# A change to a kernel

A Trainium2 kernel in raw Bass. Each change is traced through the code before it is run; then its result is given, and at the end why.

## The inputs

The reference program's inputs, by name, type and shape:

~~~text
x: float32 [2, 1024, 256]
cond_1024: float32 [2, 256]
mask_BxS_bf1: bool [2, 1024]
L0_cond_norm_g: float32 [256]
L0_cond_norm_b: float32 [256]
L0_cond_Wq: float32 [256, 256]
L0_cond_bq: float32 [256]
L0_cond_Wk: float32 [256, 256]
L0_cond_bk: float32 [256]
L0_cond_Wv: float32 [256, 256]
L0_cond_bv: float32 [256]
L0_cond_emb_W: float32 [256, 512]
L0_cond_emb_b: float32 [512]
L0_cond_sn_g: float32 [256]
L0_cond_sn_b: float32 [256]
L0_cond_out_W: float32 [256, 256]
L0_cond_out_b: float32 [256]
L1_cond_ln_g: float32 [256]
L1_cond_ln_b: float32 [256]
L1_cond_Wg: float32 [256, 256]
L1_cond_bg: float32 [256]
L1_cond_Wb: float32 [256, 256]
L1_cond_bb: float32 [256]
L1_cond_Wqkv: float32 [768, 256]
L1_cond_bqkv: float32 [768]
L1_cond_Wp: float32 [256, 256]
L1_cond_bp: float32 [256]
L1_cond_W1: float32 [1024, 256]
L1_cond_b1: float32 [1024]
L1_cond_W2: float32 [256, 1024]
L1_cond_b2: float32 [256]
L2_cond_norm1_w: float32 [256]
L2_cond_film1_w: float32 [256, 512]
L2_cond_film1_b: float32 [512]
L2_cond_q_w: float32 [256, 256]
L2_cond_q_b: float32 [256]
L2_cond_k_w: float32 [256, 256]
L2_cond_k_b: float32 [256]
L2_cond_v_w: float32 [256, 256]
L2_cond_v_b: float32 [256]
L2_cond_proj_w: float32 [256, 256]
L2_cond_proj_b: float32 [256]
L2_cond_norm2_w: float32 [256]
L2_cond_film2_w: float32 [256, 512]
L2_cond_film2_b: float32 [512]
L2_cond_mlp_w1: float32 [256, 1024]
L2_cond_mlp_b1: float32 [1024]
L2_cond_mlp_w2: float32 [1024, 256]
L2_cond_mlp_b2: float32 [256]
L3_cond_wq: float32 [256, 256]
L3_cond_bq: float32 [256]
L3_cond_wk: float32 [256, 256]
L3_cond_bk: float32 [256]
L3_cond_wv: float32 [256, 256]
L3_cond_bv: float32 [256]
L3_cond_wo: float32 [256, 256]
L3_cond_bo: float32 [256]
L3_cond_ln1_g: float32 [256]
L3_cond_ln1_b: float32 [256]
L3_cond_ada1_w: float32 [256, 512]
L3_cond_ada1_b: float32 [512]
L3_cond_ln2_g: float32 [256]
L3_cond_ln2_b: float32 [256]
L3_cond_ada2_w: float32 [256, 512]
L3_cond_ada2_b: float32 [512]
L3_cond_ff_w1: float32 [256, 1024]
L3_cond_ff_b1: float32 [1024]
L3_cond_ff_w2: float32 [1024, 256]
L3_cond_ff_b2: float32 [256]
~~~

## The kernel

This version passes the check below. Parts that the changes do not touch are left out, as marked.

~~~python
from contextlib import ExitStack
import numpy as np
import concourse.bass as bass
from concourse import mybir
F32 = mybir.dt.float32
F32R = mybir.dt.float32r
BF16 = mybir.dt.bfloat16
U8 = mybir.dt.uint8
ACT = mybir.ActivationFunctionType
ALU = mybir.AluOpType
AX = mybir.AxisListType
P = 128
B = 2
T = 1024
D = 256
H = 16
HD = D // H
NH = B * H
CC = D // P
NT = B * T // P
TT = T // P
CW = 512
NC = B * T // CW
CT = CW // P
CPB = T // CW
FF = 4 * D
FC = FF // P
PARTS = 3
Q_PARTS = (0, 0, 0, 1, 1, 2)
# ... lines 30 to 52 left out
ROWS = ["bq0", "bv0", "ob0", "gate0", "gate1", "bv1", "bp1", "bg1", "bb1", "lng1", "lnb1",
        "bv2", "bp2", "b22", "bv3", "bo3", "b23"]
ROW = {n: i for i, n in enumerate(ROWS)}
EARLY_ROWS = 5
def build(nc, ins, out):
    ctx = ExitStack()
    with ctx:
# ... lines 60 to 68 left out
        S = Sems()
# ... lines 70 to 98 left out
        def at(name, stage, value):
            stages, per_stage = COUNTS[name]
            return S[name], value + stages.index(stage) * per_stage
        X = sb("X", [P, NT, D])
# ... lines 103 to 108 left out
        wA, wA_r = sb_r("wA", [P, 4, CC, D])
# ... lines 110 to 112 left out
        rows = sb("rows", [P, len(ROWS), D])
# ... lines 114 to 128 left out
        mx = sb("mx", [P, 4, 8])
        zeros8 = sb("zeros8", [P, 8])
        msplit = sb("msplit", [P, 4, 16], BF16)
# ... lines 132 to 162 left out
        Vh = arena[:, 2 * Q4:3 * Q4].rearrange("p (i d k) -> p i d k", i=NH, d=HD)
# ... lines 164 to 168 left out
        V2 = arena[:, 2 * Q4:3 * Q4].rearrange("p (n d) -> p n d", d=D)
        PT4 = arena[:, 3 * Q4:].rearrange("p (k q) -> p k q", k=TT)
        V2_r = arena_r[:, 2 * Q4:3 * Q4].rearrange("p (n d) -> p n d", d=D)
        V2_high = hT_r[:, :, :, :, :].rearrange("p s l k t -> p (s l k t)").rearrange("p (n d) -> p n d", d=D)
        PT4_r = arena_r[:, 3 * Q4:].rearrange("p (k q) -> p k q", k=TT)
        PT4_high = [x.rearrange("p (k q) -> p k q", k=TT // 2)
                    for x in (aux_r[:, 2 * CC * CW:], split_r[:, 0:TT // 2 * CW])]
        P2 = work[:, :, :].rearrange("p (s h) t -> p s (h t)", s=2)
        G = arena[:, :].rearrange("p (s l f t) -> p s l f t", s=2, l=2, f=FC)
        G_r = arena_r[:, :].rearrange("p (s l f t) -> p s l f t", s=2, l=2, f=FC)
        wM1_r = wM_r[:, 0:4, :].rearrange("p a b -> p (a b)").rearrange("p (k n) -> p k n", k=CC)
        wM2_r = wM_r[:, 4:8, :].rearrange("p a b -> p (a b)").rearrange("p (f d) -> p f d", f=FC)
        wM1_high = work_r[:, :, :].rearrange("p a b -> p (a b)").rearrange("p (k n) -> p k n", k=CC)
        wM2_high = split_r[:, 0:FC * D].rearrange("p (f d) -> p f d", f=FC)
        QKV_W = 3 * CC * D
        w_high = {"l0": split_r[:, 2 * B * D:2 * B * D + QKV_W].rearrange("p (w k n) -> p w k n", w=3, k=CC),
                  "l1": wM_r[:, :, :].rearrange("p a b -> p (a b)")[:, 0:QKV_W].rearrange("p (w k n) -> p w k n", w=3, k=CC),
                  "l2": split_r[:, 0:QKV_W].rearrange("p (w k n) -> p w k n", w=3, k=CC)}
        w_low = {"l0": wA_r, "l1": wB_r, "l2": wA_r, "l3": wB_r}
# ... lines 188 to 190 left out
        wM1 = wM[:, 0:4, :].rearrange("p a b -> p (a b)").rearrange("p (k n) -> p k n", k=CC)
        wM2 = wM[:, 4:8, :].rearrange("p a b -> p (a b)").rearrange("p (f d) -> p f d", f=FC)
        PQK = nc.dram_tensor("pqk", (2, NH, HD, PARTS, T), BF16, kind="Internal").ap()
        OD = nc.dram_tensor("od", (NH, 2 * HD, T), F32, kind="Internal").ap()
        RD = nc.dram_tensor("rd", (NH, T), F32, kind="Internal").ap()
        MD = nc.dram_tensor("md", (NH, T), BF16, kind="Internal").ap()
        PS = ctx.enter_context(nc.psum_tensor("PS", [P, 8, CW], F32))
# ... lines 198 to 203 left out
        ready = {
            "l0_in": lambda e, c: e.wait_ge(S[f"x_{c}"], 16),
            "l0_out": lambda e, c: e.wait_ge(S["l0_y"], 2 * c + 2),
            "l1": lambda e, c: e.wait_ge(*at("x", "l0", 2 * c + 2)),
            "l1_post": lambda e, c: e.wait_ge(*at("x", "l1a", 2 * c + 2)),
            "l2_attn": lambda e, c: e.wait_ge(S["x_l1"], c + 1),
            "l2_mlp": lambda e, c: e.wait_ge(*at("x", "l2a", 2 * c + 2)),
            "l3_attn": lambda e, c: e.wait_ge(*at("x", "l2m", 2 * c + 2)),
            "l3_mlp": lambda e, c: e.wait_ge(*at("x", "l3a", 2 * c + 2)),
        }
        NORM_CHUNKS = [(n, c) for n in NORMS[:3] for c in range(NC)]
        NORM_CHUNKS += [(n, c) for b in range(B) for n in ("l1_post", "l2_attn") for c in range(b * CPB, (b + 1) * CPB)]
# ... lines 216 to 218 left out
        RMS = {"l2_attn": True, "l2_mlp": True}
        def norm_stats(dve, site, src, c):
            ready[site](dve, c)
            for k in range(CT):
                n = CT * c + k
                nc.vector.bn_stats(stats[:, n, :], src[:, n, :]).then_inc(S["stats"], 1)
# ... lines 225 to 229 left out
            if site in RMS:
                sl = slice(CT * c, CT * c + CT)
                dve.wait_ge(S["moments"], nth(site, c))
                nc.vector.tensor_tensor(ve[:, sl], mv[:, sl, 0], mv[:, sl, 0], ALU.mult).then_inc(S["msq"], 1)
                r = 2 * (NC * (site == "l2_mlp") + c)
                dve.wait_ge(S["msq"], r + 1)
                nc.vector.tensor_tensor(mv[:, sl, 1], mv[:, sl, 1], ve[:, sl], ALU.add).then_inc(S["msq"], 1)
        def norm_rstd(pool, site, c):
            sl = slice(CT * c, CT * c + CT)
            if site in RMS:
                pool.wait_ge(S["msq"], 2 * (NC * (site == "l2_mlp") + c) + 2)
            else:
                pool.wait_ge(S["moments"], nth(site, c))
            nc.gpsimd.tensor_scalar(ve[:, sl], mv[:, sl, 1], 1e-6 if site in RMS else 1e-5, None,
                                    ALU.add).then_inc(S["var_eps"], 1)
            pool.wait_ge(S["var_eps"], nth(site, c))
            nc.gpsimd.tensor_tensor(rstd[:, sl], ve[:, sl], mhalf[:, sl], ALU.pow).then_inc(S["rstd"], 1)
        def norm_apply(dve, site, src, c):
            dve.wait_ge(S["rstd"], nth(site, c))
            if c >= 2:
                site2 = "l2_attn" if site == "l1_post" else site
                dve.wait_ge(*at("transposed", site2, 2 * (c - 1)))
            for k in range(CT):
                n = CT * c + k
                if site in RMS:
                    last = nc.vector.tensor_scalar(xh[:, c % 2, k, :], src[:, n, :], rstd[:, n:n + 1],
                                                   None, ALU.mult)
                else:
                    last = nc.vector.tensor_scalar(xh[:, c % 2, k, :], src[:, n, :], mv[:, n, 0:1],
                                                   rstd[:, n:n + 1], ALU.subtract, ALU.mult)
            last.then_inc(S["xh"], 1)
        def norm_ahead(dve, site, src, c):
            norm_stats(dve, site, src, c)
            if 1 <= c < 3:
                norm_apply(dve, site, src, c - 1)
        def norm_rest(dve, site, src, c):
            if 2 <= c < NC:
                norm_apply(dve, site, src, c)
# ... lines 268 to 276 left out
        def norm_modulate(act, site, c, func=ACT.Identity):
            b = c // CPB
            i = AB[site]
            for m in range(CC):
                act.wait_ge(*at("transposed", site, 2 * c + m + 1))
                dst = [hT[:, c % 2, 1, m, :]]
                if site in SPLIT_SITES:
                    dst.append(hT_r[:, c % 2, 0, m, :])
                for d in dst:
# ... lines 286 to 288 left out
        def norm_low(pool, site, c):
            for m in range(CC):
                pool.wait_ge(*at("h", site, 2 * c + m + 1))
                nc.gpsimd.tensor_tensor(hT_r[:, c % 2, 1, m, :], hT[:, c % 2, 1, m, :],
                                        hT_r[:, c % 2, 0, m, :].bitcast(F32), ALU.subtract).then_inc(S["h_low"], 1)
# ... lines 294 to 308 left out
        def qkv_w(L, j, k, m=None):
            sl = slice(0, D) if m is None else slice(m * P, (m + 1) * P)
            high = l3_high[j] if L == "l3" else w_high[L][:, j]
            return [high[:, k, sl], w_low[L][:, j, k, sl]]
        def split_weights(pool, raw, high, low, done):
            nc.gpsimd.tensor_copy(high, raw).then_inc(S["w_high"], 1)
            w_split[0] += 1
            pool.wait_ge(S["w_high"], w_split[0])
            nc.gpsimd.tensor_tensor(low, raw, high.bitcast(F32), ALU.subtract).then_inc(done, 1)
        w_split = [0]
        def add_rows(pool, site, row):
            for c in range(NC):
                add_row(pool, site, c, row)
        def add_row(pool, site, c, row):
            pool.wait_ge(S["xh"], nth(site, c))
            bias = row(c // CPB)
            nc.gpsimd.tensor_tensor(X[:, CT * c:CT * c + CT, :], X[:, CT * c:CT * c + CT, :],
                                    bias[:, None, :].to_broadcast([P, CT, D]),
                                    ALU.add).then_inc(S["pre"], 1)
        def norms(pool, site, row=None):
            for c in range(2):
                norm_rstd(pool, site, c)
            for c in range(NC):
                norm_low(pool, site, c)
                if c + 2 < NC:
                    norm_rstd(pool, site, c + 2)
# ... lines 335 to 343 stand in the diff
        def add_to_x(dve, name, c, b0):
            dve.wait_ge(*at("pre", name, c + 1))
            for p in range(2):
                n = CT * c + 2 * p
                dve.wait_ge(*at("out", name, 2 * c + p + 1))
                nc.vector.tensor_tensor(X[:, n:n + 2, :], banks2t(b0 + p), X[:, n:n + 2, :],
                                        ALU.add).then_inc(S["x"], 1)
        def project_tiles(pe, name, c, b0, lhs, w, wait_bank=True):
            nk = len(w)
# ... lines 353 to 360 left out
        def sp_loads(sp):
# ... lines 362 to 365 left out
            sp.dma_start(wA[:, 0:4], ins["w_l0"].rearrange("w (k p) n -> p w k n", p=P)).then_inc(S["w_l0"], 16)
# ... lines 367 to 369 left out
            sp.dma_start(rows[:, EARLY_ROWS:, :], ins["rows"][EARLY_ROWS:].partition_broadcast(P)
# ... lines 371 to 378 left out
        def sp_loads_later(sp):
            sp.wait_ge(*at("x", "l0", 2 * NC))
            sp.dma_start(wA[:, 0:4], ins["w_l2"].rearrange("w (k p) n -> p w k n", p=P)).then_inc(S["w_l2"], 16)
            sp.wait_ge(*at("vp", "l1", 2 * NC))
            sp.dma_start(wM1, ins["w_m2a"].rearrange("(k p) n -> p k n", p=P)).then_inc(S["w_m2"], 16)
            sp.dma_start(wM2, ins["w_m2b"].rearrange("(k p) n -> p k n", p=P)).then_inc(S["w_m2"], 16)
        def act_loads(act):
# ... lines 386 to 389 left out
            act.dma_start(rows[:, 0:EARLY_ROWS, :], ins["rows"][0:EARLY_ROWS].partition_broadcast(P)
                          ).then_inc(S["rows"], 16)
# ... lines 392 to 410 left out
        def dve_cond(dve):
            nc.vector.memset(mhalf[:, :], -0.5)
            nc.vector.memset(zeros8[:, :], 0.0)
# ... lines 414 to 421 left out
        def dve_cond2(dve):
            dve.wait_ge(S["mask_u8"], 32)
            for q in (0, 32):
                nc.vector.tensor_scalar(maskf[q:q + 1, :], masku[q:q + 1, :], 1.0, 3e38, ALU.subtract,
# ... lines 426 to 431 left out
            nc.vector.tensor_tensor(mods[:, :, :], PS[:, 5, 0:4 * NS * B].rearrange("p (i b) -> p i b", b=B),
                                    cols[:, 0:4 * NS, None].to_broadcast([P, 4 * NS, B]), ALU.add).then_inc(S["mod"], 1)
            dve.wait_ge(S["mod"], 1)
            m4 = mods[:, :, :].rearrange("p (s h c) b -> p s h c b", s=NS, h=2)
            nc.vector.tensor_scalar(modg[:, :], m4[:, :, 0], 1.0, None, ALU.add).then_inc(S["mod"], 1)
# ... lines 437 to 445 left out
            for b in range(B):
                nc.vector.tensor_tensor(ab[:, 0:4, 1, :, b], ab[:, 0:4, 1, :, b], m4[:, 0:4, 1, :, b], ALU.add)
# ... lines 448 to 451 left out
            for b in range(B):
                r = rows[:, ROW["bg1"]:ROW["bb1"] + 1, :]
                nc.vector.tensor_tensor(abrow[:, b], banks2t(6 + b), r, ALU.add).then_inc(S["abrow"], 1)
                dve.wait_ge(S["abrow"], 3 * b + 1)
                nc.vector.tensor_tensor(xh[:, 1, b, :], abrow[:, b, 0], rows[:, ROW["lnb1"], :], ALU.mult).then_inc(S["abrow"], 1)
                dve.wait_ge(S["abrow"], 3 * b + 2)
                nc.vector.tensor_tensor(abrow[:, b, 0], abrow[:, b, 0], rows[:, ROW["lng1"], :], ALU.mult)
                nc.vector.tensor_tensor(abrow[:, b, 1], abrow[:, b, 1], xh[:, 1, b, :], ALU.add).then_inc(S["abrow"], 1)
            dve.wait_ge(S["w_l0"], 16)
            for b in range(B):
                gate = rows[:, ROW["gate0"] + b, :]
                nc.vector.tensor_tensor(gbias[:, b], rows[:, ROW["ob0"], :], gate, ALU.mult)
                last = nc.vector.tensor_tensor(wo_g[:, b], wA[:, 3], gate[:, None, :].to_broadcast([P, CC, D]), ALU.mult)
            last.then_inc(S["gated"], 1)
        def pe_l0(pe):
# ... lines 467 to 503 left out
            for g in range(NT // 2):
                pe.wait_ge(S["l0_kexp"], 2 * (g // (TT // 2)) + 2)
# ... lines 506 to 547 left out
        def act_l0(act):
            act.wait_ge(S["w_l0"], 16)
            nc.scalar.copy(w_high["l0"], wA[:, 0:3]).then_inc(S["w_l0_high"], 1)
# ... lines 551 to 571 left out
            for c in range(NC):
                for m in range(CC):
                    act.wait_ge(S["l0_qTp"], 2 * c + m + 1)
                    nc.scalar.copy(qTs[:, m, c * CW:(c + 1) * CW], bank(m)).then_inc(S["l0_qT"], 1)
            for g in range(NT // 2):
                act.wait_ge(S["l0_yp"], g + 1)
                nc.scalar.copy(q_sb[:, 2 * g:2 * g + 2, :], banks2t(6 + g % 2)).then_inc(S["l0_y"], 1)
# ... lines 579 to 583 left out
        def dve_l0(dve):
            dve_cond(dve)
            for c in range(NC + 2):
# ... lines 587 to 592 left out
                if c == 1:
                    dve.wait_ge(S["w_l0_high"], 1)
                    nc.vector.tensor_tensor(wA_r[:, 0:3], wA[:, 0:3], w_high["l0"].bitcast(F32),
                                            ALU.subtract).then_inc(S["w_l0_low"], 1)
# ... lines 597 to 599 left out
                if d == 0:
                    dve.wait_ge(S["rows"], 16)
                for p in range(2):
                    g = 2 * d + p
                    for j, (dst, r) in enumerate(((q_sb, "bq0"), (v_sb, "bv0"))):
                        dve.wait_ge(S["l0_qvp"], 2 * g + j + 1)
                        nc.vector.tensor_tensor(dst[:, 2 * g:2 * g + 2, :], banks2t(6 + j),
                                                rows[:, ROW[r], None, :].to_broadcast([P, 2, D]),
                                                ALU.add).then_inc(S["l0_qv"], 1)
# ... lines 609 to 611 left out
            for b in range(B):
                for m in range(CC):
                    i = CC * b + m
                    dve.wait_ge(S["l0_kT"], 2 * (CPB * b + CPB - 1) + m + 1)
                    nc.vector.tensor_reduce(k_nmax[:, i:i + 1], kTs[:, m, b * T:(b + 1) * T], AX.X, ALU.max,
                                            negate=True).then_inc(S["l0_kmax"], 1)
            for g in range(NT // 2):
                sl = q_red[:, 2 * g:2 * g + 2, 1, :]
                dve.wait_ge(S["l0_qexp"], g + 1)
                nc.vector.tensor_reduce(sl, q_heads(g), AX.X, ALU.add).then_inc(S["l0_qsum"], 1)
                dve.wait_ge(S["l0_qsum"], g + 1)
                nc.vector.reciprocal(sl, sl).then_inc(S["l0_qinv"], 1)
# ... lines 624 to 646 left out
        def pool_l0(pool):
            pool.wait_ge(S["consts"], 1)
            norms(pool, "l0_in")
            for g in range(NT // 2):
                pool.wait_ge(S["l0_qmax"], g + 1)
                nc.gpsimd.tensor_tensor(q_heads(g), q_heads(g),
                                        q_red[:, 2 * g:2 * g + 2, 0, :, None].to_broadcast([P, 2, H, HD]),
                                        ALU.subtract).then_inc(S["l0_qsub"], 1)
# ... lines 655 to 673 left out
        def pe_qkv(pe, L):
# ... lines 675 to 677 left out
            for c in range(NC + 1):
# ... lines 679 to 687 left out
                if d == 0 and L == "l3":
                    pe.wait_ge(*at("x", "l2m", 2 * NC))
                    pe.wait_ge(*at("gelu", "l2", FC * NC))
# ... lines 691 to 712 left out
        def act_split(act, L, i, stage):
            if stage == 0:
# ... lines 715 to 726 left out
                nc.scalar.copy(parts[:, i % 4, 0, :], qk_f32[:, i % 4, :]).then_inc(S["part0"], 1)
            else:
                act.wait_ge(*at("r1", L, i + 1))
                nc.scalar.copy(parts[:, i % 4, 1, :], rest[:, i % 4, :]).then_inc(S["part1"], 1)
        def dve_split(dve, L, i, stage):
            if stage == 0:
                if HEADS[L]["rope"]:
# ... lines 734 to 748 left out
                    nc.vector.tensor_tensor(qk_f32[:, i % 4, :], qk_f32[:, i % 4, :], rest[:, i % 4, :],
                                            ALU.add).then_inc(S["rot"], 1)
            else:
# ... lines 752 to 754 left out
                nc.vector.tensor_tensor(rest[:, i % 4, :], qk_f32[:, i % 4, :], parts[:, i % 4, 0, :],
                                        ALU.subtract).then_inc(S["r1"], 1)
        def pool_split(pool, L, i):
            pool.wait_ge(*at("part1", L, i + 1))
            nc.gpsimd.tensor_tensor(parts[:, i % 4, 2, :], rest[:, i % 4, :], parts[:, i % 4, 1, :],
                                    ALU.subtract).then_inc(S["part2"], 1)
        def pool_qkv(pool, L, row, prepare=None):
# ... lines 762 to 765 left out
            for c in range(NC + 1):
# ... lines 767 to 773 left out
                if c < NC:
                    add_row(pool, SITE[L], c, row)
# ... lines 776 to 786 left out
        def dve_qkv(dve, L):
# ... lines 788 to 790 left out
            for c in range(NC + 2):
# ... lines 792 to 800 left out
                b = d // CPB
                for p in range(2):
                    dve.wait_ge(*at("vp", L, 2 * d + p + 1))
                    for q in range(2):
                        k = (CT * d + 2 * p + q) % TT
                        last = nc.vector.tensor_tensor(
                            Vh[:, b * H:(b + 1) * H, :, k],
                            PS[:, 2 + p, q * D:(q + 1) * D].rearrange("p (h d) -> p h d", h=H),
                            rows[:, ROW[HEADS[L]["bv"]], :].rearrange("p (h d) -> p h d", h=H), ALU.add)
# ... lines 810 to 812 left out
        def sp_parts(sp, L, pieces):
            for i in pieces:
                j, c = i % (2 * CC), i // (2 * CC)
                qk, m = j // 2, j % 2
                h0 = (c // CPB) * H + m * (H // 2)
                t0 = (c % CPB) * CW
# ... lines 819 to 821 left out
        def v(it, per_head, e, const=0):
            k = per_head * e + const
            return k if it is None else it * (4 * per_head) + k
# ... lines 825 to 830 left out
        def heads_loop(eng, step):
            step(None, 0)
            with eng.Fori(0, NH // 4 - 1) as it:
                for e in range(1, 5):
                    step(it, e)
            for e in range(NH - 3, NH):
# ... lines 837 to 839 left out
        def last_of(it, e, ahead):
            return it is None and e + ahead >= NH
        def pe_heads(pe, L):
            def max_tile(it, e, t, half):
                s = e % LDS
                if t == 0 and half == 0:
                    pe.wait_ge(*at(f"stack_{s}", L, v4(it, e, 16 * HEADS[L]["loads"])))
                r = 2 * t + half
                if it is not None or 16 * e + r >= 2:
                    pe.wait_ge(*at("max_used", L, v(it, 16, e, r - 1)))
                nc.tensor.matmul(bank(4 + half), QS[0:MAX_ROWS, s, t * P:(t + 1) * P],
                                 KS[0:MAX_ROWS, s, half * CW:(half + 1) * CW],
                                 start=True, stop=True).then_inc(S["max_scores"], 1)
            def max_turn(it, e):
                pe.wait_ge(*at("max_split", L, v(it, 1, e, 1)))
                if it is not None or e >= 2:
                    pe.wait_ge(*at("out_used", L, v(it, 1, e, -1)))
                nc.tensor.transpose(PS[:, 6 + e % 2, 256:320].bitcast(BF16)[0:16, 0:P], msplit[:, e % 4, :],
                                    identb[:, :]).then_inc(S["max_turned"], 1)
            def scores(it, e, t):
# ... lines 860 to 864 left out
                for half in range(2):
                    last = nc.tensor.matmul(bank(2 * (t % 2) + half), KS[0:EXP_ROWS, s, t * P:(t + 1) * P],
                                            QS[0:EXP_ROWS, s, half * CW:(half + 1) * CW], start=True, stop=True)
                last.then_inc(S["scores"], 1)
            def values(it, e, t):
# ... lines 870 to 874 left out
                for j in range(4):
                    last = nc.tensor.matmul(PS[32 * j:32 * j + 32, 6 + e % 2, 0:256], Vc[:, e % 2, :, t],
                                            PT[:, t % 4, 256 * j:256 * j + 256], start=(t == 0), stop=(t == TT - 1))
                last.then_inc(S["values"], 1)
            def step(it, e):
                for t in range(TT):
                    ahead, u = (1, t + TT // 2) if t < TT // 2 else (2, t - TT // 2)
                    if it is None and e == NH - 2 and t == TT - 2:
                        pe.wait_ge(*at("max_used", L, 16 * NH))
# ... lines 884 to 891 left out
                    elif it is not None or e:
                        values(it, e - 1, TT - 1)
                    if t == 5 and not last_of(it, e, 1):
                        max_turn(it, e + 1)
            if L == "l1":
# ... lines 897 to 899 left out
            for e, t in [(0, t) for t in range(TT)] + [(1, t) for t in range(TT // 2)]:
                for half in range(2):
                    max_tile(None, e, t, half)
# ... lines 903 to 907 left out
            values(None, NH - 1, TT - 1)
        def act_heads(act, L):
            def turned(it, e):
                act.wait_ge(*at("max_turned", L, v(it, 1, e, 1)))
                nc.scalar.copy(mrow[:, e % 4, :], PS[:, 6 + e % 2, 256:320].bitcast(BF16)[0:16, 0:P]
                               ).then_inc(S["max_copied"], 1)
            def out_copy(it, e):
# ... lines 915 to 917 left out
                nc.scalar.copy(OE[:, e % 2, :], PS[:, 6 + e % 2, 0:256]).then_inc(S["out_used"], 1)
            def step(it, e):
                for t in range(TT):
# ... lines 921 to 931 left out
            out_copy(None, NH - 1)
        def dve_heads(dve, L):
            def head(it, e):
                for r in range(2 * TT):
                    dve.wait_ge(*at("max_scores", L, v(it, 16, e, r + 1)))
                    nc.vector.tensor_reduce(nmx[:, e % 4, r:r + 1], bank(4 + r % 2), AX.X, ALU.max,
                                            negate=True).then_inc(S["max_used"], 1)
                dve.wait_ge(*at("max_used", L, v(it, 16, e, 16)))
                halves = nmx[:, e % 4, :].rearrange("p (t h) -> p t h", h=2)
                nc.vector.tensor_tensor(mx[:, e % 4, :], halves[:, :, 0], halves[:, :, 1],
                                        ALU.min).then_inc(S["max_min"], 1)
            with dve.Fori(0, NH // 4 - 1) as it:
                for e in range(4):
                    head(it, e)
            for e in range(NH - 4, NH):
# ... lines 947 to 961 stand in the diff
                i = head_at(it, e)
                if it is not None or e >= LDS:
                    sp.wait_ge(*at("scores", L, v(it, 8, e, 8 - 8 * LDS)))
                for qk, dst in ((0, QS), (1, KS)):
                    groups = [(0, 3), (3, 5), (5, 6)]
                    for lo, hi in groups:
                        rows_ = dst[HD * lo:HD * hi, s, :]
                        if qk == 0:
                            src = PQK[qk, bass.ds(i, 1), :, Q_PARTS[lo], :].to_broadcast([hi - lo, HD, T])
                        else:
                            src = PQK[qk, bass.ds(i, 1), :, 0:hi - lo, :].rearrange("i d s t -> i s d t")
                        sp.dma_start(rows_, src).then_inc(S[f"stack_{s}"], 16)
                if L == "l3":
# ... lines 975 to 986 left out
            def max_row(it, e):
                sp.wait_ge(*at("max_copied", L, v(it, 1, e, 1)))
                sp.dma_start(QS[ROW_MAX:ROW_MAX + 2, e % LDS, :].rearrange("p (t c) -> p t c", t=TT),
                             mrow[:, e % 4, :]).then_inc(S[f"max_row_{e % LDS}"], 16)
            def sums(b):
                sp.dma_start(Rs[:, b, :], OD[b * H:(b + 1) * H, HD, :].rearrange("i (j t) -> i j t", j=TT)
                             ).then_inc(S["sums"], 16)
            def sums_back(b):
                sp.wait_ge(*at("sums_inv", L, b + 1))
                sp.dma_start(RD[b * H:(b + 1) * H, :].rearrange("i (j t) -> i j t", j=TT), Rs[:, b, :]
                             ).then_inc(S["sums_back"], 16)
                sp.wait_ge(*at("sums_back", L, 16 * (b + 1)))
                for c in range(b * CPB, (b + 1) * CPB):
                    t0 = (c % CPB) * CW
# ... lines 1001 to 1005 left out
            def step(it, e):
                if it is None and e == NH - 3:
# ... lines 1008 to 1010 left out
                    for c in range(CPB):
# ... lines 1012 to 1020 left out
                if it is None and e == NH - 3:
                    sums_back(0)
            sp.wait_ge(*at("ones", L, 1))
            if L == "l1":
# ... lines 1025 to 1028 left out
            if L == "l1":
# ... lines 1030 to 1046 left out
            if L == "l1":
                sp_loads_later(sp)
            heads_loop(sp, step)
            store(None, NH - 1)
            for s in range(2):
                sp.wait_ge(*at(f"stored_{s}", L, 16 * (NH // 2)))
            sums(1)
            for c in range(CPB, NC):
# ... lines 1055 to 1057 left out
        XN = {"l1": "l1a", "l3": "l3a"}
        def load_out(sp, L, c):
            b, t0 = c // CPB, (c % CPB) * CW
            for m in range(CC):
                h0 = b * H + m * (H // 2)
                sp.dma_start(OTn[:, c % 2, m, :], OD[h0:h0 + H // 2, 0:HD, t0:t0 + CW]
                             ).then_inc(S[f"heads_out_{c % 2}"], 16)
        def dve_invert(dve, L, b):
            r = Rs[:, b, :]
            dve.wait_ge(*at("sums", L, 16 * (b + 1)))
            nc.vector.reciprocal(r, r).then_inc(S["sums_raw"], 1)
# ... lines 1069 to 1076 stand in the diff
        def pe_heads_out(pe, L, b):
            for c in range(b * CPB, (b + 1) * CPB):
                pe.wait_ge(*at("on", L, c + 1))
                project_tiles(pe, XN[L], c, 4,
                              lambda k, q: [OTn[:, c % 2, k, q * P:(q + 1) * P]],
                              [[HEADS[L]["w"][:, 3, k, :]] for k in range(CC)])
        def dve_l1_post(dve, b):
            def scale(c):
                dve.wait_ge(S["xh"], nth("l1_post", c))
# ... lines 1086 to 1088 left out
            def add(c):
                sl = X[:, CT * c:CT * c + CT, :]
                dve.wait_ge(S["l1_scaled"], c + 1)
                dve.wait_ge(S["l1_shifted"], c + 1)
                nc.vector.tensor_tensor(sl, sl, xh[:, c % 2], ALU.add).then_inc(S["x_l1"], 1)
                norm_stats(dve, "l2_attn", X, c)
            first, second = b * CPB, b * CPB + 1
            for c in (first, second):
                add_to_x(dve, "l1a", c, 4)
                norm_stats(dve, "l1_post", X, c)
            norm_apply(dve, "l1_post", X, first)
            scale(first)
            norm_apply(dve, "l1_post", X, second)
            add(first)
# ... lines 1103 to 1108 stand in the diff
                norm_rstd(pool, "l1_post", c)
            for c in range(b * CPB, (b + 1) * CPB):
                sl = X[:, CT * c:CT * c + CT, :]
# ... lines 1112 to 1121 stand in the diff
                if c == 0:
                    continue
                d = c - 1
                if c == CPB:
                    pe.wait_ge(S["l2_qk"], 4)
                    pe_heads_out(pe, "l1", 1)
                h_ready(pe, "l2_attn", d)
                if d == 0:
                    pe.wait_ge(*at("out_used", "l1", NH))
                pe.wait_ge(*at("x", "l1a", 4 if d == 0 else 2 * NC))
                for j in range(2 * CC):
                    if d:
                        pe.wait_ge(S["l2_qk"], 4 * (d - 1) + j + 1)
                    for k in range(CC):
                        last = product(bank(4 + j), qkv_w("l2", j // 2, k, j % 2), h_chunk("l2_attn", k, d),
                                       k == 0, k == CC - 1)
                    last.then_inc(S["l2_qkp"], 1)
                if c in (1, CPB):
                    norm_transpose(pe, "l2_attn", c)
                for p in range(2):
                    if d:
                        pe.wait_ge(S["l2_v"], 2 * (d - 1) + p + 1)
                    for q in range(2):
                        for k in range(CC):
                            last = product(PS[:, 2 + p, q * D:(q + 1) * D],
                                           h_tile("l2_attn", k, CT * d + 2 * p + q), qkv_w("l2", 2, k),
                                           k == 0, k == CC - 1)
                    last.then_inc(S["l2_vp"], 1)
            pe.wait_ge(S["l2_qk"], 4 * NC)
            pe.wait_ge(S["l2_v"], 2 * NC)
            def scores(n):
                if n >= 2:
                    pe.wait_ge(S["l2_exp"], n - 1)
                b = n // TT
                for half in range(2):
                    for k in range(CC):
                        last = nc.tensor.matmul(bank(2 * (n % 2) + half), QT2[:, k, n * P:(n + 1) * P],
                                                KT2[:, k, b * T + half * CW:b * T + (half + 1) * CW],
                                                start=(k == 0), stop=(k == CC - 1))
                last.then_inc(S["l2_scores"], 1)
# ... lines 1162 to 1168 stand in the diff
                    if k % 4 == 3:
# ... lines 1170 to 1178 stand in the diff
                    for k in range(TT):
                        high, low = (x[:, b * TT + k, m * P:(m + 1) * P] for x in (V2_high, V2_r))
                        last = product(bank(6), [high, low], [PT4_high[k // 4][:, k % 4, :], PT4_r[:, k, :]],
                                       k == 0, k == TT - 1)
                    last.then_inc(S["l2_op"], 1)
            def project(c):
                pe.wait_ge(S["l2_oT"], 2 * c + 2)
                for q in range(CT):
                    n = CT * c + q
                    if n % 2 == 0 and n:
                        pe.wait_ge(*at("x", "l2a", n // 2))
                    for k in range(CC):
                        last = nc.tensor.matmul(PS[:, 7, (q % 2) * D:(q % 2 + 1) * D],
                                                OTn[:, c % 2, k, q * P:(q + 1) * P], wA[:, 3, k, :],
# ... lines 1193 to 1205 left out
        def act_l2(act):
            def values_copy(c):
                for m in range(CC):
# ... lines 1209 to 1211 left out
                    nc.scalar.copy(OTn[:, c % 2, m, :], bank(6)).then_inc(S["l2_oT"], 1)
            for c in range(NC + 1):
                if c < NC and c not in (1, CPB):
                    norm_modulate(act, "l2_attn", c)
                if c:
                    for j in range(2 * CC):
                        d = c - 1
                        act.wait_ge(S["l2_qkp"], 4 * d + j + 1)
                        dst = (QT2 if j < 2 else KT2)[:, j % 2, d * CW:(d + 1) * CW]
                        nc.scalar.activation(dst, bank(4 + j), ACT.Identity,
                                             bias=cols[:, COL_L2 + j:COL_L2 + j + 1]).then_inc(S["l2_qk"], 1)
                if c in (1, CPB):
                    norm_modulate(act, "l2_attn", c)
# ... lines 1225 to 1234 left out
                    l2_turn_copy(act, n - 1, 1)
            values_copy(NC - 1)
        def l2_turn_copy(eng, n, half):
            q = n % CT
            eng.wait_ge(S["l2_turned"], 2 * n + half + 1)
            if n >= CT and q == 0:
                eng.wait_ge(S["l2_op"], 2 * (n // CT))
            src = PS[:, 4 + half, :].rearrange("p (k q) -> p k q", k=4)
            dst = PT4[:, 4 * half:4 * half + 4, q * P:(q + 1) * P]
# ... lines 1244 to 1265 stand in the diff
            for p in range(2):
                g = 2 * c + p
                dve.wait_ge(S["l2_vp"], g + 1)
                nc.vector.tensor_tensor(V2[:, 2 * g:2 * g + 2, :], banks2t(2 + p),
                                        rows[:, ROW["bv2"], None, :].to_broadcast([P, 2, D]),
                                        ALU.add).then_inc(S["l2_v"], 1)
        def dve_l2(dve):
            for c in range(1, NC):
                l2_values(dve, c)
# ... lines 1275 to 1281 left out
            def add(c):
                dve.wait_ge(S["l2_rinv"], CT * (c + 1))
                dve.wait_ge(*at("pre", "l2a", c + 1))
                for p in range(2):
                    dve.wait_ge(*at("out", "l2a", 2 * c + p + 1))
                    for q in range(2):
                        k = CT * c + 2 * p + q
                        last = nc.vector.scalar_tensor_tensor(X[:, k, :], PS[:, 7, q * D:(q + 1) * D],
                                                              rinv2[:, k:k + 1], X[:, k, :], ALU.mult, ALU.add)
                    last.then_inc(S["x"], 1)
                norm_ahead(dve, "l2_mlp", X, c)
            maximum(0)
            for n in range(NT):
                if n + 1 < NT:
                    maximum(n + 1)
# ... lines 1297 to 1302 stand in the diff
        def pe_mlp(pe, L, site):
            for c in range(NC + 2):
                late = L == "l3" and c == CPB
                if c < NC and not late:
                    norm_transpose(pe, site, c)
                if late:
                    pe.wait_ge(*at("gelu", L, FC))
                    pe_heads_out(pe, "l3", 1)
                if 1 <= c <= NC:
# ... lines 1312 to 1318 stand in the diff
                        if d == 0:
                            pe.wait_ge(*at("out_used", "l3", NH))
                        pe.wait_ge(*at("x", "l3a", 4 if d == 0 else 2 * NC))
                    for f in range(FC):
                        u = FC * d + f
                        if u >= 4:
                            pe.wait_ge(*at("gelu", L, u - 3))
                        for k in range(CC):
                            last = product(bank(4 + u % 4), [w[:, k, f * P:(f + 1) * P] for w in (wM1_high, wM1_r)],
# ... lines 1328 to 1331 left out
                if c >= 2:
                    d = c - 2
                    pe.wait_ge(*at("gelu_low", L, FC * (d + 1)))
                    project_tiles(pe, MLP[L], d, 2,
                                  lambda k, q: [G_r[:, d % 2, l, k, q * P:(q + 1) * P] for l in range(2)],
                                  [[wM2_high[:, k, :], wM2_r[:, k, :]] for k in range(FC)])
        def act_mlp(act, L, site, col):
            for c in range(NC + 1):
                late = L == "l3" and c == CPB
                if c < NC and not late:
                    norm_modulate(act, site, c)
                if c:
# ... lines 1344 to 1346 left out
                    for f in range(FC):
                        act.wait_ge(*at("hid", L, FC * d + f + 1))
                        for dst in (G[:, d % 2, 1, f, :], G_r[:, d % 2, 0, f, :]):
                            last = nc.scalar.activation(dst, bank(4 + (FC * d + f) % 4), ACT.Gelu,
# ... lines 1351 to 1354 left out
        def gelu_low(dve, L, c):
            for f in range(FC):
                dve.wait_ge(*at("gelu", L, FC * c + f + 1))
                nc.vector.tensor_tensor(G_r[:, c % 2, 1, f, :], G[:, c % 2, 1, f, :],
                                        G_r[:, c % 2, 0, f, :].bitcast(F32),
                                        ALU.subtract).then_inc(S["gelu_low"], 1)
        def dve_l2_mlp(dve):
            dve.wait_ge(S["l2_op"], 2 * NC)
            dve.wait_ge(S["w_m2"], 32)
            nc.vector.tensor_copy(wM2_high, wM2).then_inc(S["w_m2_high"], 1)
            dve.wait_ge(S["w_m2_high"], 1)
            nc.vector.tensor_tensor(wM2_r, wM2, wM2_high.bitcast(F32), ALU.subtract
                                    ).then_inc(at("mlp_w_high", "l2", 0)[0], 1)
            for c in range(NC + 2):
                norm_rest(dve, "l2_mlp", X, c)
                if 1 <= c <= NC:
                    gelu_low(dve, "l2", c - 1)
                if c >= 2:
                    add_to_x(dve, "l2m", c - 2, 2)
# ... lines 1374 to 1379 stand in the diff
                chunks = range(b * CPB, (b + 1) * CPB)
                for c in chunks:
                    add_to_x(dve, "l3a", c, 4)
                    norm_stats(dve, "l3_mlp", X, c)
                for c in chunks:
                    norm_apply(dve, "l3_mlp", X, c)
            for c in range(NC):
                if c + 1 < NC:
                    gelu_low(dve, "l3", c + 1)
# ... lines 1389 to 1391 left out
        def _(sp):
            sp_loads(sp)
            sp_heads(sp, "l1")
# ... lines 1395 to 1399 left out
            sp.dma_start(wM1, ins["w_m3a"].rearrange("(k p) n -> p k n", p=P)).then_inc(S["w_m3"], 16)
            sp.dma_start(wM2, ins["w_m3b"].rearrange("(k p) n -> p k n", p=P)).then_inc(S["w_m3"], 16)
            sp_heads(sp, "l3")
# ... lines 1403 to 1408 left out
        def _(act):
# ... lines 1410 to 1413 left out
            act_qkv(act, "l1")
            act_heads(act, "l1")
            act_l2(act)
            act_mlp(act, "l2", "l2_mlp", COL_M2)
            act_qkv(act, "l3")
            act_heads(act, "l3")
            act_mlp(act, "l3", "l3_mlp", COL_M3)
        @block.vector
        def _(dve):
            dve_l0(dve)
            dve_qkv(dve, "l1")
            dve_heads(dve, "l1")
            dve_heads_out(dve, "l1", 0)
            dve_l1_post(dve, 0)
            dve_heads_out(dve, "l1", 1)
            l2_values(dve, 0)
            dve_l1_post(dve, 1)
            dve_l2(dve)
            dve_l2_mlp(dve)
            dve_qkv(dve, "l3")
            dve_heads(dve, "l3")
            dve_l3_mlp(dve)
        @block.gpsimd
        def _(pool):
            def row(name):
# ... lines 1439 to 1450 stand in the diff
            split_weights(pool, wM1, wM1_high, wM1_r, done)
            norm_rstd(pool, "l2_mlp", NC - 1)
            for c in range(NC):
                norm_low(pool, "l2_mlp", c)
                add_row(pool, "l2_mlp", c, row("b22"))
            pool.wait_ge(*at("x", "l2a", 2 * NC))
            pool.wait_ge(S["w_l3"], 16)
            split_weights(pool, wB[:, 0:2], qk_high, wB_r[:, 0:2], S["w_l3_low"])
            split_weights(pool, wB[:, 4:6], qks_high, wB_r[:, 4:6], S["w_l3_low"])
            def split_values():
# ... lines 1461 to 1471 stand in the diff
        def _(pe):
            pe_l0(pe)
            pe_qkv(pe, "l1")
            pe_heads(pe, "l1")
            pe_l2(pe)
            pe_mlp(pe, "l2", "l2_mlp")
            pe_qkv(pe, "l3")
            pe_heads(pe, "l3")
            pe_mlp(pe, "l3", "l3_mlp")
def kernel(**inputs):
# ... lines 1482 to 1503 left out
    rows = np.stack([l(0, "bq"), l(0, "bv"), l(0, "out_b"), a["cond_1024"][0], a["cond_1024"][1],
# ... lines 1505 to 1515 left out
    arrays = {
# ... lines 1517 to 1519 left out
        "rows": rows,
# ... lines 1521 to 1524 left out
        "w_l2": np.stack([l(2, "q_w"), l(2, "k_w"), l(2, "v_w"), l(2, "proj_w")]),
# ... lines 1526 to 1540 left out
~~~

## The check

Each version is built for the chip and then run in the instruction-level simulator with its race detector on. The run must end, and the outputs must be finite and agree with the reference within bounds. A version can fail by a data race, a semaphore race, a deadlock, NaN or inf, wrong values, a read of memory that it has not written, or a refusal by the build. The simulator fills memory that was never written with NaN and refuses most reads of bytes that still belong to an earlier tile.

## Change 1, to the kernel above

~~~diff
--- before.py
+++ after.py
@@ -335,9 +335,8 @@
                 if row:
                     add_row(pool, site, c, row)
         def norms_of(pool, site, b, row):
-            if site == "l3_mlp":
-                for c in range(b * CPB, (b + 1) * CPB):
-                    norm_rstd(pool, site, c)
+            for c in range(b * CPB, (b + 1) * CPB):
+                norm_rstd(pool, site, c)
             for c in range(b * CPB, (b + 1) * CPB):
                 norm_low(pool, site, c)
                 add_row(pool, site, c, row)
@@ -947,15 +946,22 @@
                 head(None, e)
                 if e == NH - 2:
                     dve_invert(dve, L, 0)
-        def pool_heads(pool, L):
-            with pool.Fori(0, NH // 4) as it:
+        def pool_heads(pool, L, loaded, pieces):
+            def head(it, e):
+                pool.wait_ge(*at("max_min", L, v(it, 1, e, 1)))
+                nc.gpsimd.tensor_tensor(msplit[:, e % 4, 0:8], mx[:, e % 4, :], zeros8[:, :],
+                                        ALU.add).then_inc(S["max_hi"], 1)
+                pool.wait_ge(*at("max_hi", L, v(it, 1, e, 1)))
+                nc.gpsimd.tensor_tensor(msplit[:, e % 4, 8:16], mx[:, e % 4, :], msplit[:, e % 4, 0:8],
+                                        ALU.subtract).then_inc(S["max_split"], 1)
+            with pool.Fori(0, NH // 4 - 1) as it:
                 for e in range(4):
-                    pool.wait_ge(*at("max_min", L, v(it, 1, e, 1)))
-                    nc.gpsimd.tensor_tensor(msplit[:, e, 0:8], mx[:, e, :], zeros8[:, :],
-                                            ALU.add).then_inc(S["max_hi"], 1)
-                    pool.wait_ge(*at("max_hi", L, v(it, 1, e, 1)))
-                    nc.gpsimd.tensor_tensor(msplit[:, e, 8:16], mx[:, e, :], msplit[:, e, 0:8],
-                                            ALU.subtract).then_inc(S["max_split"], 1)
+                    head(it, e)
+            pool.wait_ge(*loaded)
+            for e in range(NH - 4, NH):
+                head(None, e)
+                if e - (NH - 4) < len(pieces):
+                    split_weights(pool, *pieces[e - (NH - 4)])
         def sp_heads(sp, L):
             def stack(it, e):
                 s = e % LDS
@@ -1069,8 +1075,6 @@
             dve.wait_ge(*at("sums_raw", L, b + 1))
             nc.vector.tensor_scalar(r, r, HEADS[L]["rsum"], None, ALU.mult).then_inc(S["sums_inv"], 1)
         def dve_heads_out(dve, L, b):
-            if b:
-                dve_invert(dve, L, b)
             for c in range(b * CPB, (b + 1) * CPB):
                 dve.wait_ge(*at(f"heads_out_{c % 2}", L, 64 * (c // 2 + 1)))
                 nc.vector.tensor_tensor(OTn[:, c % 2], OTn[:, c % 2], RT[:, c % 2], ALU.mult).then_inc(S["on"], 1)
@@ -1103,6 +1107,8 @@
             scale(second)
             norm_apply(dve, "l2_attn", X, first)
             add(second)
+            if b == 0:
+                dve_invert(dve, "l1", 1)
             norm_apply(dve, "l2_attn", X, second)
         def pool_l1_post(pool, b):
             for c in range(b * CPB, (b + 1) * CPB):
@@ -1112,10 +1118,16 @@
                 pool.wait_ge(S["xh"], nth("l1_post", c))
                 nc.gpsimd.tensor_tensor(sl, sl, abrow[:, b, 1, None, :].to_broadcast([P, CT, D]),
                                         ALU.add).then_inc(S["l1_shifted"], 1)
+                if c % CPB:
+                    norm_low(pool, "l2_attn", c - 1)
                 norm_rstd(pool, "l2_attn", c)
+            for c in range(b * CPB, (b + 1) * CPB):
+                if c % CPB:
+                    norm_low(pool, "l2_attn", c)
+                add_row(pool, "l2_attn", c, lambda b: rows[:, ROW["bp2"], :])
         def pe_l2(pe):
             pe.wait_ge(S["w_l2"], 16)
-            pe.wait_ge(S["w_l2_low"], 1)
+            pe.wait_ge(S["w_l2_low"], 3)
             for c in range(NC + 1):
                 if c < NC and c not in (1, CPB):
                     norm_transpose(pe, "l2_attn", c)
@@ -1162,7 +1174,8 @@
             def turn(n):
                 pe.wait_ge(S["l2_exp"], n + 1)
                 if n:
-                    pe.wait_ge(S["l2_turn_used"], 2 * n)
+                    for half in range(2):
+                        pe.wait_ge(S[f"l2_turn_used_{half}"], n)
                 for k in range(TT):
                     last = nc.tensor.transpose(PS[:, 4 + k // 4, (k % 4) * P:(k % 4 + 1) * P],
                                                P2[:, n % 2, k * P:(k + 1) * P], ident[:, :])
@@ -1170,9 +1183,9 @@
                         last.then_inc(S["l2_turned"], 1)
             def values(c):
                 b = c // CPB
-                pe.wait_ge(S["l2_turn_low"], 2 * CT * (c + 1))
-                if c == 0:
-                    pe.wait_ge(S["l2_v_low"], 1)
+                for half in range(2):
+                    pe.wait_ge(S[f"l2_turn_low_{half}"], CT * (c + 1))
+                pe.wait_ge(S["l2_v_low"], b + 1)
                 for m in range(CC):
                     if c or m:
                         pe.wait_ge(S["l2_oT"], 2 * c + m)
@@ -1244,22 +1257,20 @@
             high = PT4_high[half][:, :, q * P:(q + 1) * P]
             if half:
                 nc.scalar.copy(dst, src)
-                nc.scalar.copy(high, src).then_inc(S["l2_turn_used"], 1)
+                nc.scalar.copy(high, src).then_inc(S["l2_turn_used_1"], 1)
             else:
                 nc.vector.tensor_copy(dst, src)
-                nc.vector.tensor_copy(high, src).then_inc(S["l2_turn_used"], 1)
+                nc.vector.tensor_copy(high, src).then_inc(S["l2_turn_used_0"], 1)
+                eng.wait_ge(S["l2_turn_used_0"], n + 1)
+                nc.vector.tensor_tensor(PT4_r[:, 0:4, q * P:(q + 1) * P], dst, high.bitcast(F32),
+                                        ALU.subtract).then_inc(S["l2_turn_low_0"], 1)
         def pool_l2(pool):
-            pool.wait_ge(S["l2_v"], 2 * NC)
-            pool.wait_ge(S["l2_vp"], 2 * NC)
-            split_weights(pool, V2, V2_high, V2_r, S["l2_v_low"])
             for n in range(NT):
                 q = n % CT
-                pool.wait_ge(S["l2_turn_used"], 2 * n + 2)
-                for half in range(2):
-                    sl = (slice(None), slice(4 * half, 4 * half + 4), slice(q * P, (q + 1) * P))
-                    nc.gpsimd.tensor_tensor(PT4_r[sl], PT4[sl],
-                                            PT4_high[half][:, :, q * P:(q + 1) * P].bitcast(F32),
-                                            ALU.subtract).then_inc(S["l2_turn_low"], 1)
+                pool.wait_ge(S["l2_turn_used_1"], n + 1)
+                sl = (slice(None), slice(4, 8), slice(q * P, (q + 1) * P))
+                nc.gpsimd.tensor_tensor(PT4_r[sl], PT4[sl], PT4_high[1][:, :, q * P:(q + 1) * P].bitcast(F32),
+                                        ALU.subtract).then_inc(S["l2_turn_low_1"], 1)
                 if n and q == 0:
                     norm_rstd(pool, "l2_mlp", n // CT - 1)
         def l2_values(dve, c):
@@ -1297,6 +1308,14 @@
                 dve.wait_ge(S["l2_exp"], n + 1)
                 nc.vector.reciprocal(rinv2[:, n:n + 1], sum2[:, n:n + 1]).then_inc(S["l2_rinv"], 1)
                 l2_turn_copy(dve, n, 0)
+                if n < B:
+                    sl = slice(n * TT, (n + 1) * TT)
+                    dve.wait_ge(S["l2_v"], 2 * NC)
+                    dve.wait_ge(S["l2_vp"], 2 * NC)
+                    nc.vector.tensor_copy(V2_high[:, sl], V2[:, sl]).then_inc(S["l2_v_high"], 1)
+                    dve.wait_ge(S["l2_v_high"], n + 1)
+                    nc.vector.tensor_tensor(V2_r[:, sl], V2[:, sl], V2_high[:, sl].bitcast(F32),
+                                            ALU.subtract).then_inc(S["l2_v_low"], 1)
                 if n and n % CT == 0:
                     add(n // CT - 1)
             add(NC - 1)
@@ -1312,7 +1331,7 @@
                     d = c - 1
                     h_ready(pe, site, d)
                     if d == 0:
-                        pe.wait_ge(*at("mlp_w_high", L, 2))
+                        pe.wait_ge(*at("mlp_w_high", L, 2 if L == "l2" else 4))
                     if L == "l2" and d == 0:
                         pe.wait_ge(*at("x", "l2a", 2 * NC))
                     if L == "l3":
@@ -1374,6 +1393,8 @@
                     norm_ahead(dve, "l3_attn", X, c - 2)
         def dve_l3_mlp(dve):
             for b in range(B):
+                if b:
+                    dve_invert(dve, "l3", b)
                 dve_heads_out(dve, "l3", b)
                 if b:
                     gelu_low(dve, "l3", 0)
@@ -1439,12 +1460,10 @@
                 return lambda b: rows[:, ROW[name], :]
             pool_l0(pool)
             pool_qkv(pool, "l1", row("bp1"))
-            pool_heads(pool, "l1")
-            pool.wait_ge(S["w_l2"], 16)
-            split_weights(pool, wA[:, 0:3], w_high["l2"], wA_r[:, 0:3], S["w_l2_low"])
+            pool_heads(pool, "l1", (S["w_l2"], 16),
+                       [(wA[:, w], w_high["l2"][:, w], wA_r[:, w], S["w_l2_low"]) for w in range(3)])
             for b in range(B):
                 pool_l1_post(pool, b)
-                norms_of(pool, "l2_attn", b, row("bp2"))
             pool_l2(pool)
             pool.wait_ge(S["w_m2"], 32)
             done, _ = at("mlp_w_high", "l2", 0)
@@ -1461,11 +1480,11 @@
                 pool.wait_ge(*at("hid", "l2", FC * NC))
                 split_weights(pool, wB[:, 2:3], v_high[:, 0:1], wB_r[:, 2:3], S["w_l3_low"])
             pool_qkv(pool, "l3", row("bo3"), split_values)
-            pool_heads(pool, "l3")
-            pool.wait_ge(S["w_m3"], 32)
-            done, _ = at("mlp_w_high", "l3", 0)
-            split_weights(pool, wM1, wM1_high, wM1_r, done)
-            split_weights(pool, wM2, wM2_high, wM2_r, done)
+            half = FC // 2
+            pool_heads(pool, "l3", (S["w_m3"], 32),
+                       [(wM1[:, k], wM1_high[:, k], wM1_r[:, k], done) for k in range(CC)] +
+                       [(wM2[:, k:k + half], wM2_high[:, k:k + half], wM2_r[:, k:k + half], done)
+                        for k in (0, half)])
             for b in range(B):
                 norms_of(pool, "l3_mlp", b, row("b23"))
         @block.tensor
~~~

### Trace

1. Hunks in order.
- `norms_of`: the `l3_mlp` guard on `norm_rstd` goes.
- `pool_heads`: takes `loaded, pieces`. It loops one trip less, unrolls four heads and interleaves `split_weights`.
- `dve_heads_out`: loses `dve_invert`, which reappears in `dve_l1_post` (b == 0) and `dve_l3_mlp` (b == 1).
- `pool_l1_post`: takes over `norm_low` and `add_row` of `l2_attn`. `pe_l2` waits for `w_l2_low` at 3.
- `l2_turn_used` and `l2_turn_low` split per half (PSUM banks 4 and 5). The half-0 subtraction moves to Vector.
- The V2 split moves from Pool to Vector, per batch, with new `l2_v_high`; `l2_v_low` now reaches 2.
- The l3 `mlp_w_high` wait becomes 4. Callers pass 3 and 4 pieces.

2. `norms_of`: the remaining caller is `norms_of(pool, "l3_mlp", ...)`, for which the guard was always true. The old `l2_attn` call is deleted along with it. No change for l3.

3. `pool_heads` counts. NH = 32, so `Fori(0, 7)` covers it = 0..6 with waits it*4+e+1: 1..4, a middle trip it = 3 gives 13..16, the last gives 25..28. The unrolled heads 28..31 use `v(None,1,e,1)` = 29..32. Slots `e % 4` run 0..3. The split counter `w_split` is a Python number, and every call here lies outside the Fori, so emission order equals execution order on Pool and each `w_high` wait names its own increment.

4. Can the wait on `loaded` hang? For l1 the load is in `sp_loads_later`, issued before `heads_loop(sp, step)`; its waits are `x` of l0 and `vp` of l1, both earlier than the heads. For l3 the `w_m3` loads come before `sp_heads(sp, "l3")`. Pool stalling at head 28 delays `max_split`, but neither load waits for that. No cycle.

5. Do the earlier split writes hit live bytes? l1 writes `split_r[:, 0:1536]` and wA in place; l3 writes `work_r`, `split_r[:, 0:2048]` and wM in place. Reaching head 28 needs `max_min`, hence `max_scores` from PE, which follows all of `pe_qkv` on PE, so weight readers are finished. Head 28 belongs to batch 1 with m = 1, so its stack needs the last chunks' parts, and Vector and Scalar users of qkv scratch precede it. Could a buffer used inside the heads alias these? The allocations are left out. The old placement followed `max_split` of head 31, when exp and values of the last heads were still to come, so heads' own exp buffers were already exposed to these writes. No printed line shows an alias.

6. Piece counts. l1: three pieces, three increments of `w_l2_low`, and the wait is 3. l3: two of wM1 (`wM1[:, k]`, 1024 columns) and two of wM2 (`k:k+4` of FC = 8), four increments. `at("mlp_w_high", L, 4)` adds one stage of l2, which makes two increments (Pool's wM1 and Vector's wM2). The l2 count did not change, so a base of 2 stays right whatever l3 makes, l3 being the last stage. The COUNTS entry itself is left out. `done` is assigned from `at("mlp_w_high", "l2", 0)` before it is used in the l3 list; it is the same semaphore.

7. `dve_invert(dve, "l1", 1)` now sits before `norm_apply(dve, "l2_attn", X, second)`. It waits for `sums` at 32. SP issues `sums(1)` after `store(None, NH - 1)` and the `stored` waits, which need the last `out_used` from Scalar and PE, with nothing of `l2_attn` chunk 1. The SP steps at NH-3 need `sums_inv` 1, which Vector gave inside `dve_heads`. So it completes. `sums_raw` and `sums_inv` order is still 0 then 1, and SP's `sums_back(1)` waits for 2. For l3 the call precedes `dve_heads_out(dve, "l3", 1)`, the same place as before.

8. `pool_l1_post`, b = 0: c = 0 shifts and runs `norm_rstd(l2_attn, 0)`; c = 1 shifts chunk 1, then `norm_low(0)`, then `norm_rstd(1)`. Is `norm_low(0)` a deadlock? It needs `h` for chunk 0: Scalar's modulate, PE's `norm_transpose` at c = 0, Vector's `norm_apply(l2_attn, first)`. The latter needs rstd of chunk 0 (already given) and precedes `add(second)`. PE first waits for `w_l2_low` 3, given before `pool_l1_post`. It proceeds.

9. Second loop, b = 0: `add_row(0)`, then `norm_low(1)`, `add_row(1)`. `norm_low(1)` needs PE's transpose at c = 1, which follows the chunk-0 products; those need `h_low` of chunk 0, given. PE at c = 2 needs `h_low` of chunk 1, issued before b = 1 begins. For b = 1: `norm_low(2)` needs PE's c = 2 transpose, which needs rstd of chunk 2, given. PE's c = 3 transpose needs `norm_rstd(3)`, which follows `norm_low(2)` and needs nothing of c = 3. The `h_low` order is 0, 1, 2, 3; rstd order is unchanged; `pre` order is unchanged. `add_row` waits for `xh`, so X is overwritten only after Vector has read it.

10. Turn halves. Vector at n copies bank 4 to `dst` and `high`, increments `l2_turn_used_0` to n+1, waits for it, then subtracts in place. The first copy has no increment, but the Vector queue is strict FIFO (the Trainium skill's PSUM page), and the wait is on the later copy. PE's `turn(n)` waits for both halves at n, so neither bank 4 nor 5 is overwritten under a reader. `values(c)` waits for each half at 4(c+1): 4, 8, 12, 16; each has one producer and 16 increments.

11. Did Pool's dropped half-0 wait protect something? Pool next writes `wM1_high` over `work`, where P2 lies. Its last wait in `pool_l2` is `l2_turn_used_1` at 16; Scalar waited for `l2_turned` 32, so every PE transpose of P2 is complete. Closed by `eng.wait_ge(S["l2_turned"], 2 * n + half + 1)`.

12. V2 on Vector. At n = 0 it handles tiles 0..7, at n = 1 tiles 8..15. `V2_high` is all of hT; `l2_vp` at 2*NC means PE has finished its last hT read, and `l2_v` orders V2's own writes. The high copy is then waited on (`l2_v_high` n+1) before the in-place subtraction. `values(0)` and `values(1)` wait for 1, `values(2)` for 2. Vector's `l2_op` wait at n = 4 needs `values(0)`, whose inputs from Vector end at n = 3, so no cycle. Vector may write SBUF from SBUF inputs, as `wA_r` in `dve_l0` shows.

13. The removed Pool waits on `l2_v` and `l2_vp`: Pool no longer touches V2 or hT there, so nothing depended on them. Its half-1 subtraction reads what Scalar wrote under `l2_turn_used_1`. New semaphore names come through `S[...]`; the class is left out.

14. Weighing: no fault was found in the printed lines. The riskiest new access is `V2_high` over hT from Vector, closed by `dve.wait_ge(S["l2_vp"], 2 * NC)`; next are the early weight splits, resting on unseen allocations. The forecast is a pass.

Verdict before the run: it passes the check (chance of passing: 83 in 100).

### Result

The version passed the check.

## Why change 1 passed

A near version failed with a semaphore race:

~~~text
SemaphoreRace: DVE (I-3264) waits for semaphore $179 l2_turn_used >= 1, which can be met by DVE (I-3262) (incremented it to 1) and also by Activation (I-1411) (incremented it to 2): on hardware the wait may pass after either.
~~~

From that version to this one:

~~~diff
--- before.py
+++ after.py
@@ -1175,5 +1175,6 @@
                 pe.wait_ge(S["l2_exp"], n + 1)
                 if n:
-                    pe.wait_ge(S["l2_turn_used"], 2 * n)
+                    for half in range(2):
+                        pe.wait_ge(S[f"l2_turn_used_{half}"], n)
                 for k in range(TT):
                     last = nc.tensor.transpose(PS[:, 4 + k // 4, (k % 4) * P:(k % 4 + 1) * P],
@@ -1257,9 +1258,9 @@
             if half:
                 nc.scalar.copy(dst, src)
-                nc.scalar.copy(high, src).then_inc(S["l2_turn_used"], 1)
+                nc.scalar.copy(high, src).then_inc(S["l2_turn_used_1"], 1)
             else:
                 nc.vector.tensor_copy(dst, src)
-                nc.vector.tensor_copy(high, src).then_inc(S["l2_turn_used"], 1)
-                eng.wait_ge(S["l2_turn_used"], 2 * n + 1)
+                nc.vector.tensor_copy(high, src).then_inc(S["l2_turn_used_0"], 1)
+                eng.wait_ge(S["l2_turn_used_0"], n + 1)
                 nc.vector.tensor_tensor(PT4_r[:, 0:4, q * P:(q + 1) * P], dst, high.bitcast(F32),
                                         ALU.subtract).then_inc(S["l2_turn_low_0"], 1)
@@ -1267,5 +1268,5 @@
             for n in range(NT):
                 q = n % CT
-                pool.wait_ge(S["l2_turn_used"], 2 * n + 2)
+                pool.wait_ge(S["l2_turn_used_1"], n + 1)
                 sl = (slice(None), slice(4, 8), slice(q * P, (q + 1) * P))
                 nc.gpsimd.tensor_tensor(PT4_r[sl], PT4[sl], PT4_high[1][:, :, q * P:(q + 1) * P].bitcast(F32),
~~~

The easiest place to break was the turn of P2, where Vector and Scalar each drain one PSUM half. Vector now needs its own copies finished before it subtracts in place: `eng.wait_ge(S["l2_turn_used_0"], n + 1)`. Only Vector increments `l2_turn_used_0`, once per n, so n + 1 can mean only its own copy of tile n. PE waits for each half at n and Pool waits for `l2_turn_used_1` at n + 1, each again with a single producer.

The near version kept one `l2_turn_used` for both halves. Vector waited there for 2n + 1, and at n = 0 that is 1. The message shows the value 1 reachable by Vector's copy and also by Scalar's copy of the other half, since nothing orders the two. If Scalar came first, the wait could pass with Vector's `high` copy unfinished, and the subtraction would read it too early.

The old shared counter was sound because its waiters asked for totals: PE for 2n, Pool for 2n + 2. PE's next turn waits for both increments of the turn before, so an even total means both halves are done. The odd wait broke that. The rule comes from the message: a wait must not be satisfiable by an increment that it did not count, unless that increment is ordered after the wait or after the increments that the wait counted.

On a chip. No chip run of this version is shown, and a pass in the simulator leaves that open.

The trace in hindsight. The forecast was right. Step 10 decided it: "each has one producer and 16 increments" recounts as NT = B * T // P = 16 for each half, with waits 4, 8, 12, 16. That phrase counts `l2_turn_low`; the printed code gives each `l2_turn_used` half one producer as well, which closes the risk. The step did not ask what a shared counter would do.

Step 9 says of `add_row` "X is overwritten only after Vector has read it", resting on `xh`, which is sound, and step 5's "`split_r[:, 0:2048]`" and "`split_r[:, 0:1536]`" recount correctly as FC * D = 2048 and 3 * CC * D = 1536.

The left-out allocations (step 5), COUNTS (step 6) and the semaphore class (step 13) were open; the pass settles them for the checker only.

To carry over. When a change makes one of two engines that increment a shared semaphore wait for its own increment, check whether the other engine's increment can reach that value first; a semaphore per producer closes it.
